# A change to a kernel

A Trainium2 kernel in Tile. Each change is traced through the code before it is run; then its result is given, and at the end why.

## The inputs

From the reference program:

~~~python
kernel_name = 'mk_adj_preln_d4_adj_256_f066d0'
~~~

The reference program's inputs, by name, type and shape:

~~~text
x: float32 [128, 64, 256]
adj: float32 [64, 64]
L0_gnn_Wg0: float32 [256, 256]
L0_gnn_bg0: float32 [256]
L0_gnn_Wg1: float32 [256, 256]
L0_gnn_bg1: float32 [256]
L0_gnn_Wih: float32 [4, 1024, 256]
L0_gnn_Whh: float32 [4, 1024, 256]
L0_gnn_bih: float32 [4, 1024]
L0_gnn_bhh: float32 [4, 1024]
L1_gnn_W1: float32 [512, 256]
L1_gnn_b1: float32 [512]
L1_gnn_g1: float32 [512]
L1_gnn_be1: float32 [512]
L1_gnn_W2: float32 [256, 512]
L1_gnn_b2: float32 [256]
L1_gnn_g2: float32 [256]
L1_gnn_be2: float32 [256]
L2_gnn_W: float32 [3, 256, 256]
L2_gnn_bias: float32 [256]
L3_gnn_Wqkv: float32 [256, 768]
L3_gnn_Wo: float32 [256, 256]
~~~

## The kernel

This version passes the check below. Parts that the changes do not touch are left out, as marked.

~~~python
from contextlib import ExitStack
import concourse.bass as bass
import concourse.tile as tile
from concourse import mybir
from concourse.bass import ts
from concourse.masks import make_identity
from concourse._compat import with_exitstack
F32 = mybir.dt.float32
AF = mybir.ActivationFunctionType
ALU = mybir.AluOpType
AX = mybir.AxisListType
P = 128
EPS = 1e-5
NEG = -1e30
@with_exitstack
def kernel_body(ctx: ExitStack, tc: tile.TileContext, a: dict, out: bass.AP):
    nc = tc.nc
    x = a["x"]
    B, T, D = x.shape
    NT = B * T
    KC = D // P
    SUP = 512
    NS = NT // SUP
    Q = SUP // P
# ... lines 25 to 27 left out
    SG = GRP // SUP
    H1 = a["W1T"].shape[1]
    HC = H1 // P
# ... lines 31 to 33 left out
    assert T == 64 and D == 256 and NT % GRP == 0
# ... lines 35 to 38 left out
    const = ctx.enter_context(tc.tile_pool(name="const", bufs=1))
    lns = ctx.enter_context(tc.tile_pool(name="lns", bufs=3))
    dram = ctx.enter_context(tc.tile_pool(name="dram", bufs=1, space=bass.MemoryType.DRAM))
    hpool = ctx.enter_context(tc.tile_pool(name="hpool", bufs=1))
    sums_of = ctx.enter_context(tc.tile_pool(name="sums_of", bufs=1, reuse_waits="tile"))
    lstm = ExitStack()
    lwb = lstm.enter_context(tc.tile_pool(name="lwb", bufs=1))
    def other_end(name, bufs):
        scope = ExitStack()
        return scope, scope.enter_context(tc.tile_pool(name=name, bufs=bufs, side="right"))
    last, hlast = other_end("hlast", 1)
    odd_weights, lwa = other_end("lwa", 1)
    graph_weights, first = other_end("first", 1)
    banks = {}
    def new_banks(**n):
        for scope, _ in reversed(list(banks.values())):
            scope.close()
        banks.clear()
        for name, bufs in n.items():
            scope = ExitStack()
            banks[name] = scope, scope.enter_context(tc.tile_pool(
                name=name, bufs=bufs, space=bass.MemoryType.PSUM, reuse_waits="tile"))
    def bank(pool="psum"):
        return banks[pool][1].tile([P, 512], F32, tag="ps", name="ps")
    new_banks(psum=8)
    def load_const(name, src, shape, pool=const, queue=nc.sync):
        t = pool.tile(shape, F32, tag=name, name=name)
        queue.dma_start(t, src)
        return t
    def row_bcast(name, src, n, pool=const, queue=nc.sync):
        return load_const(name, bass.AP(tensor=src.tensor, offset=src.offset, ap=[[0, P], [1, n]]),
                          [P, n], pool, queue)
    def weight(name, src, pool=const, queue=nc.sync):
        k, m = src.shape
        return load_const(name, src.rearrange("(c p) m -> p c m", p=P), [P, k // P, m], pool, queue)
    ident = const.tile([P, P], F32, tag="ident", name="ident")
    make_identity(nc, ident)
    ones = first.tile([P, P], F32, tag="ones", name="ones")
# ... lines 77 to 82 stand in the diff
        for r in range(0, P, T):
            nc.scalar.dma_start(t[r : r + T, r : r + T], src)
        return t
    adjT_bd = block_diag("adjT_bd", a["adjT"])
    adj_bd = block_diag("adj_bd", a["adj"])
    bg0 = row_bcast("bg0", a["bg0"], D, first, nc.scalar)
    warm = const.tile([P, 1], F32, tag="warm", name="warm")
    nc.scalar.activation(warm, mhalf[:, 0:1], AF.Relu)
    con = {}
    def more_constants():
        con["wg1p"] = weight("wg1p", a["Wg1"], first)
        con["wg1"] = first.tile([P, 7, P], F32, tag="wg1", name="wg1")
        for o in range(2):
            for c in range(2):
                nc.gpsimd.tensor_copy(con["wg1"][:, 2 * o + c, :], con["wg1p"][:, c, ts(o, P)])
        con["bg1"] = load_const("bg1", a["bg1"], [P, KC], first)
        con["bih"] = load_const("bih", a["bih"], [P, NL, NM])
        con["bhh"] = load_const("bhh", a["bhh"], [P, NL, NM])
        con["bn1"] = load_const("bn1", a["bn1"], [P, 3, HC])
        con["bn2"] = load_const("bn2", a["bn2"], [P, 3, KC])
        con["w1"] = hlast.tile([P, 7, 2, P], F32, tag="w1", name="w1")
        for o in range(2):
            for c in range(2):
                nc.sync.dma_start(con["w1"][:, 2 * o + c], a["W1T"].rearrange(
                    "(c p) (g o m) -> o c p g m", c=2, p=P, o=2, m=P)[o, c])
    lbias = const.tile([P, NL, NM], F32, tag="lbias", name="lbias")
    rs_col = const.tile([P, 1], F32, tag="rs_col", name="rs_col")
    rsb = first.tile([P, D], F32, tag="rsb", name="rsb")
    rs_row = first.tile([P, P], F32, tag="rs_row", name="rs_row")
    ahT = const.tile([P, P], F32, tag="ahT", name="ahT")
    deg = const.tile([P, 4], F32, tag="deg", name="deg")
    parts = first.tile([P, 4, P], F32, tag="parts", name="parts")
    parts_d = dram.tile([P, 4, P], F32, tag="parts_d", name="parts_d")
    def row_sums():
        nc.vector.reduce_sum(rs_col, adj_bd, axis=AX.X)
        nc.vector.tensor_scalar_mul(rsb, bg0, rs_col)
        ps = bank()
        nc.tensor.matmul(ps[:, :P], ones, adjT_bd, start=True, stop=True)
        nc.vector.tensor_copy(rs_row, ps[:, :P])
    def adjacencies():
        nc.vector.tensor_add(lbias, con["bih"], con["bhh"])
# ... lines 124 to 135 left out
    def degrees_root():
        nc.gpsimd.tensor_tensor(deg[:, 3:4], deg[:, 0:1], mhalf[:, 0:1], ALU.pow)
# ... lines 138 to 151 left out
    def normalize(dd):
        ps = bank()
        nc.tensor.matmul(ps[:, :P], ones, dd, start=True, stop=True)
        nc.vector.scalar_tensor_tensor(ahT, ahT, deg[:, 3:4], ps[:, :P], op0=ALU.mult, op1=ALU.mult)
    def bcast_q(t):
        return t[:, None, :].to_broadcast([P, Q, t.shape[1]])
    def norm_of(pool, src):
        st = pool.tile([P, Q, 6], F32, tag="ln_st", name="ln_st")
        mv = pool.tile([P, Q, 2], F32, tag="ln_mv", name="ln_mv")
        rn = pool.tile([P, 2, Q], F32, tag="ln_rn", name="ln_rn")
        for q in range(Q):
            nc.vector.bn_stats(st[:, q, :], src[:, q, :])
            nc.vector.bn_aggr(mv[:, q, :], st[:, q, :])
        nc.vector.tensor_scalar_add(rn[:, 0, :], mv[:, :, 1], EPS)
        nc.gpsimd.tensor_tensor(rn[:, 0, :], rn[:, 0, :], mhalf[:, :Q], ALU.pow)
        nc.vector.scalar_tensor_tensor(rn[:, 1, :], mv[:, :, 0], -1.0, rn[:, 0, :],
                                       op0=ALU.mult, op1=ALU.mult)
        return rn
    def normalize_relu(h, src, rn):
        for q in range(Q):
            nc.scalar.activation(h[:, q, :], src[:, q, :], AF.Relu,
                                 bias=rn[:, 1, q : q + 1], scale=rn[:, 0, q : q + 1])
    def layernorm_relu(pool, src, tag="ln_h", bufs=None):
        rn = norm_of(pool, src)
        h = pool.tile([P, Q, D], F32, tag=tag, name=tag, bufs=bufs)
        normalize_relu(h, src, rn)
        return h
    def aggregate(pool, h, mT, tag, bufs=None):
        g = pool.tile([P, KC, SUP], F32, tag=tag, name=tag, bufs=bufs)
        for c in range(KC):
            p_ = bank()
# ... lines 183 to 186 left out
    def to_token_major(src, add, dst):
        for q2 in range(0, Q, 2):
            p_ = bank().rearrange("p (q d) -> p q d", q=2)
            for q in range(2):
                for c in range(KC):
                    nc.tensor.transpose(p_[:, q, ts(c, P)], src(c, q2 + q), ident)
            nc.vector.tensor_add(dst[:, q2 : q2 + 2, :], add[:, q2 : q2 + 2, :], p_)
    hT = [(hpool if g < NG - 1 else hlast).tile([P, KC, GRP], F32, tag=f"hT{g}", name=f"hT{g}")
          for g in range(NG)]
    def place(s):
        return hbuf[s // SG], (s % SG) * SUP
# ... lines 198 to 203 left out
    def pipelined(gens, skew, live=()):
        gens, live, r = list(gens), list(live), 0
        while gens or live:
            if gens and r % skew == 0:
                live.insert(0, gens.pop(0))
            live = [g for g in live if next(g, "end") != "end"]
# ... lines 210 to 212 left out
    OF = (None, A11, A12, S4, A22, S1, S2, S3)
    def load_lstm(src, tag, pool):
        w = pool.tile([P, 7, 4, P], F32, tag=tag, name=tag)
        v = src.rearrange("(c p) (g h m) -> h c p g m", p=P, g=4, m=P)
# ... lines 217 to 227 left out
    ROUND, HALF = 10.0, SUP // 2
    with tc.tile_pool(name="pa", bufs=2) as pa, tc.tile_pool(name="pax", bufs=3) as pax:
        events, wih0, made = [], [], []
        def graph_part(s):
            t0, v = ROUND * s, {}
            def at(t, fn, *args):
                events.append((t0 + t, len(events), fn, args))
            def load():
                v["xt"] = pax.tile([P, Q, D], F32, tag="xt", name="xt")
                for part in ([slice(q, q + 1) for q in range(Q)] if s < 2 else [slice(0, Q)]):
                    nc.sync.dma_start(v["xt"][:, part, :], x_r[s, :, part, :])
            def new_norm():
                v["st"] = pa.tile([P, Q, 6], F32, tag="ln_st", name="ln_st", bufs=3)
                v["mv"] = pa.tile([P, Q, 2], F32, tag="ln_mv", name="ln_mv", bufs=3)
                v["rn"] = pa.tile([P, 2, Q], F32, tag="ln_rn", name="ln_rn", bufs=3)
                v["h"] = pa.tile([P, Q, D], F32, tag="ln_h", name="ln_h")
            def stats(q):
                nc.vector.bn_stats(v["st"][:, q, :], v["xt"][:, q, :])
                nc.vector.bn_aggr(v["mv"][:, q, :], v["st"][:, q, :])
            def root(qs):
                rn = v["rn"][:, 0, qs]
                nc.vector.tensor_scalar_add(rn, v["mv"][:, qs, 1], EPS)
                nc.gpsimd.tensor_tensor(rn, rn, mhalf[:, : qs.stop - qs.start], ALU.pow)
            def shift(qs):
                nc.vector.scalar_tensor_tensor(v["rn"][:, 1, qs], v["mv"][:, qs, 0], -1.0,
                                               v["rn"][:, 0, qs], op0=ALU.mult, op1=ALU.mult)
            def relu(q):
                nc.scalar.activation(v["h"][:, q, :], v["xt"][:, q, :], AF.Relu,
                                     bias=v["rn"][:, 1, q : q + 1], scale=v["rn"][:, 0, q : q + 1])
            def aggregate0(g, h, c):
                if c == 0:
                    v[g] = pa.tile([P, KC, SUP], F32, tag=g, name=g)
                p_ = v["p", g, c] = bank()
# ... lines 261 to 281 left out
            def sums(k):
                if k == 0:
                    v["t"] = pa.tile([P, 4, HALF], F32, tag="t", name="t")
                t = v["t"]
                nc.gpsimd.tensor_sub(t[:, k], *((g_(0, 1), g_(0, 0)), (g_(1, 1), t[:, 0]),
                                                (g_(1, 1), g_(0, 1)), (g_(1, 0), t[:, 1]))[k])
            def product(name, j):
                new = ("q", name) not in v
                if new:
                    v["q", name] = bank()[:, :HALF]
                x_ = (g_(0, 0), g_(1, 0), g_(1, 1), *(v["t"][:, k] for k in (3, 0, 1, 2)))[j - 1]
                nc.tensor.matmul(v["q", name], con["wg1"][:, OF[j], :], x_, start=new,
                                 stop=(name, j) in (("a", 4), ("b", 3), ("c", 2)), skip_group_check=True)
# ... lines 295 to 301 left out
            def add(o, n, name):
                h2 = v["h2"][:, o, ts(n, HALF)]
                nc.vector.tensor_add(h2, h2, v["q", name])
# ... lines 305 to 337 left out
            late, end = 0, s == NS - 1
# ... lines 339 to 391 left out
        for _, _, fn, args in sorted(events, key=lambda e: e[:2]):
# ... lines 393 to 395 left out
    pb, front = [], ExitStack()
    def zslot(s, c):
        g, c0 = place(s)
        return g[:, c, c0 : c0 + SUP] if c < KC else zb[s][:, c - KC, :]
    def yslot(s, o):
        n, c = {(0, 0): (0, 0), (1, 1): (0, 1), (1, 0): (1, 1), (0, 1): (1, 0)}[s % 2, o]
        return zslot(s - s % 2 + n, c)
    firsts = [{} for _ in range(NS)]
    class First:
        def __init__(self, s, pool="psum"):
            self.s, self.v, self.pool = s, firsts[s], pool
        def load(self):
            self.v["xt"] = pb[0].tile([P, Q, D], F32, tag="xt", name="xt")
# ... lines 409 to 420 left out
                nc.vector.tensor_add(v["xt"][:, qs], v["xt"][:, qs], v["T", k])
# ... lines 422 to 425 left out
            nc.gpsimd.tensor_add(v["xt"][:, qs], v["xt"][:, qs], v["h"][:, qs])
        def store(self):
            nc.sync.dma_start(x1d[self.s], self.v["xt"])
        def stats(self, q):
            v = self.v
            if q == 0:
                v["st"] = lns.tile([P, Q, 6], F32, tag="ln_st", name="ln_st")
                v["mv"] = lns.tile([P, Q, 2], F32, tag="ln_mv", name="ln_mv")
                v["rn"] = lns.tile([P, 2, Q], F32, tag="ln_rn", name="ln_rn")
            nc.vector.bn_stats(v["st"][:, q, :], v["xt"][:, q, :])
            nc.vector.bn_aggr(v["mv"][:, q, :], v["st"][:, q, :])
# ... lines 437 to 442 left out
        def relu(self, q):
            v = self.v
            nc.scalar.activation(v["h"][:, q, :], v["xt"][:, q, :], AF.Relu,
                                 bias=v["rn"][:, 1, q : q + 1], scale=v["rn"][:, 0, q : q + 1])
# ... lines 447 to 456 left out
    lg = lstm.enter_context(tc.tile_pool(name="lg", bufs=1, reuse_waits="tile"))
    lh1 = lstm.enter_context(tc.tile_pool(name="lh1", bufs=1, reuse_waits="tile"))
    even_state = ExitStack()
    lh0 = even_state.enter_context(tc.tile_pool(name="lh0", bufs=1, reuse_waits="tile"))
    events = []
    def at(t, fn, *args):
        events.append((t, len(events), fn, args))
# ... lines 464 to 479 left out
    def input_sums(st, j):
        b = [[cols(blk, c, st["p"], j) for c in range(KC)] for blk in st["blk"]]
        t = st["tx"] = []
        for k in range(4):
            t.append(wide(lg.tile([P, 512], F32, tag=f"tx{k}", name="tx")[:, : st["N"]]))
# ... lines 485 to 497 left out
    def state_sums(st, engine):
        N = st["N"]
# ... lines 500 to 503 left out
        yield engine.tensor_sub(h[:, 1, 0], h[:, 1, 1], h[:, 1, 0])
        yield engine.tensor_sub(t[:, 2, :N], h[:, 0, 1], t[:, 1, :N])
    def gate(t0, st, j, l, w, gi, fn):
        N = st["N"]
        blk, r = st["blk"], {}
        wih, whh = w
        def product(bank_, k):
            if bank_ not in r:
                r[bank_] = bank()
            first_ = (bank_, k) in (("a", 1), ("b", 5), ("c", 2))
            p_, tx = r[bank_], st["tx"]
            x_ = (cols(blk[0], 0, st["p"], j), cols(blk[0], 1, st["p"], j),
                  cols(blk[1], 1, st["p"], j), *(tx[i] if i < len(tx) else None for i in (3, 0, 1, 2)))[k - 1]
            nc.tensor.matmul(wide(p_[:, :N]), wih[0][:, OF[k], gi, :], x_,
                             start=first_, stop=(j == 0), skip_group_check=True)
            if j:
                h, th = st["h"], st["th"]
                h_ = (h[:, 0, 0, :N], h[:, 0, 1, :N], h[:, 1, 1, :N], th[:, 2, :N], th[:, 0, :N],
                      th[:, 1, :N], h[:, 1, 0, :N])[k - 1]
                nc.tensor.matmul(p_[:, :N], whh[0][:, OF[k], gi, :], h_,
                                 start=False, stop=True, skip_group_check=True)
        def slot(n, hc):
            return r["G"][:, n, hc, :N]
        def new():
            r["G"] = lg.tile([P, 2, KC, 512], F32, tag="gate", name="gate", bufs=5)
        def act(n, hc, bank_=None):
            m = gi * KC + hc
            to = r["G"][:, :, hc, :N] if n is None else slot(n, hc)
            nc.scalar.activation(to, r[bank_][:, :N] if bank_ else to, fn,
                                 bias=lbias[:, l, m : m + 1])
        def add(n, hc, bank_):
            nc.vector.tensor_add(slot(n, hc), slot(n, hc), r[bank_][:, :N])
        def copy(op, n, hc, bank_):
            op(slot(n, hc), r[bank_][:, :N])
        at(t0 - 0.01, new)
        for k, (bank_, pr) in {0: ("c", 2), 1: ("a", 1), 3: ("b", 5), 5: ("a", 6), 9: ("a", 7),
                               11: ("b", 3), 13: ("a", 4)}.items():
            at(t0 + k, product, bank_, pr)
        at(t0 + 2, copy, nc.scalar.copy, 0, 0, "a")
        at(t0 + 3.1, add, 0, 0, "c")
        at(t0 + 4, copy, nc.vector.tensor_copy, 1, 1, "b")
        at(t0 + 6, copy, nc.scalar.copy, 1, 0, "a")
        at(t0 + 10, add, 1, 1, "a")
        at(t0 + 11, act, 1, 1)
        at(t0 + 12, add, 1, 0, "b")
        at(t0 + 13.2, act, None, 0)
        at(t0 + 14.2, act, 0, 1, "a")
        return r, t0 + 15
    def both(fn, st, *tiles):
        def one(n):
            fn(*((t["G"] if isinstance(t, dict) and "G" in t else st["c"])[:, n, :, : st["N"]]
# ... lines 555 to 558 left out
    def step(t0, st, j, last, l, w, short_next):
        p = st["p"]
        u = 1 / 1.72 if j else 1 / 0.86
        sums = input_sums(st, j)
        for k in (-0.7, 0.1, 6.3, 7.1):
            at(t0 + k, next, sums)
        g, end, t = {}, {}, t0
        for name, gi, fn in GATES:
            if j or name != "f":
                g[name], end[name] = gate(t, st, j, l, w, gi, fn)
                t += 7
        if j == 0:
            def new_cell():
                st["c"] = st["pool"].tile([P, 2, KC, 512], F32, tag="cell", name="cell")
            e = end["g"]
# ... lines 574 to 579 left out
        else:
# ... lines 581 to 584 left out
            e, when, h_at = end["f"], (0, 6 * u, 11 * u), t + 8.6
# ... lines 586 to 589 left out
            for n in range(2):
                at(end["g"] + 0.1 * n, mul, n)
# ... lines 592 to 598 left out
        if not last:
            sums = state_sums(st, nc.vector if j else nc.gpsimd)
            for k in range(4):
                at(h_at + 1.6 + k * 0.8, next, sums)
        return t
    wt = {l: ([], []) for l in range(NL)}
    def load(l, which):
        src, tag = (a["WihT"], "wih") if which == 0 else (a["WhhT"], "whh")
        wt[l][which].append(load_lstm(src[l], tag, lwb if which or l % 2 else lwa))
    t = 0.0
    wt[0][0].append(wih0[0])
# ... lines 610 to 629 left out
    def make_room():
        even_state.close()
        odd_weights.close()
        pb.append(front.enter_context(tc.tile_pool(name="pb", bufs=3, side="right",
                                                   reuse_waits="tile")))
    def ag_sums(i, k, engine=nc.gpsimd):
        (b11, b21), (b12, b22) = ([firsts[2 * i + n]["ag"][:, c, :] for c in range(KC)]
# ... lines 637 to 642 left out
        engine.tensor_sub(*((t1, b12, b11), (t2, b22, t1), (b12, b22, b12), (t4, b21, t2))[k])
    def begin(s, t_load, t_turn=None, t_stats=None, t_relu=None, t_agg=None):
# ... lines 645 to 650 left out
        def stats():
            for q in range(Q):
                f.stats(q)
            f.root()
        def relus():
            for q in range(Q):
                f.relu(q)
        def aggs():
            for c in range(KC):
                f.agg(c)
                f.agged(c, nc.vector.tensor_copy)
        for when, fn in ((t_load, f.load), (t_turn, turned), (t_stats, stats), (t_relu, relus), (t_agg, aggs)):
            if when:
                at(t + when, fn)
    at(t + 8.4, make_room)
    begin(0, 10.5, 12.5, 12.6, 16.5, 28.3)
    begin(1, 11.5, 18.8, 18.9, 22.7, 30)
    begin(2, 13, 22.9, 23.0, 27.2)
    begin(3, 17, 30.6, 36.1)
    begin(4, 23)
    for k in range(4):
        at(t + 35.3 + 0.1 * k, ag_sums, 0, k, nc.vector)
    for _, _, fn, args in sorted(events, key=lambda e: e[:2]):
        fn(*args)
    lstm.close()
    def bn_coeffs(pool, co, stats, c0, c1, prm, name):
        n = c1 - c0
        mv = pool.tile([P, n, 2], F32, tag=f"{name}mv{c0}", name=f"{name}mv")
        for c in range(n):
            nc.vector.bn_aggr(mv[:, c, :], stats[:, c0 + c, :, :].rearrange("p s k -> p (s k)"))
        scale, shift, v = (co[:, k, c0:c1] for k in range(3))
        nc.vector.tensor_scalar_add(v, mv[:, :, 1], EPS)
        nc.gpsimd.tensor_tensor(v, v, mhalf[:, :n], ALU.pow)
# ... lines 684 to 689 stand in the diff
    hbuf = [spare.tile([P, KC, GRP], F32, tag="hS", name="hS"), *hT]
    with tc.tile_pool(name="pz", bufs=1, reuse_waits="tile") as pz:
        w2 = pz.tile([P, 7, 2, P], F32, tag="w2", name="w2")
        for o in range(2):
            for c in range(2):
                nc.sync.dma_start(w2[:, 2 * o + c], a["W2T"].rearrange(
                    "(k c p) (o m) -> o c p k m", c=2, p=P, m=P)[o, c])
        zb = [pz.tile([P, HC - KC, SUP], F32, tag=f"z{s}", name=f"z{s}") for s in range(NS)]
        st1 = pz.tile([P, HC, NS, 6], F32, tag="st1", name="st1")
        st2 = pz.tile([P, KC, NS, 6], F32, tag="st2", name="st2")
        for k in range(4):
# ... lines 701 to 706 stand in the diff
        def half(i, g):
            t0, r = GATE * (2 * i + g), {}
            z = {(n, o): zslot(2 * i + n, 2 * g + o) for n in range(2) for o in range(2)}
            def product(name, j):
                new = name not in r
                if new:
                    r[name] = bank("gates")
                (b11, b21), (b12, b22) = ([firsts[2 * i + n]["ag"][:, c, :] for c in range(KC)]
                                          for n in range(2))
                t1, t2, t4 = firsts[0]["t"]
                x_ = (b11, b21, b22, t4, t1, t2, b12)[j - 1]
                nc.tensor.matmul(r[name], con["w1"][:, OF[j], g, :], x_, start=new,
                                 stop=(name, j) in (("a", 4), ("b", 3), ("c", 2)), skip_group_check=True)
            def evict(n, o, name):
                m = 2 * g + o
                nc.scalar.activation(z[n, o], r[name], AF.Identity, bias=con["bn1"][:, 0, m : m + 1])
            def add(n, o, name):
# ... lines 724 to 741 stand in the diff
            for k, t in enumerate((-4.3, 0.9, 2.2, 3.5) if i else ()):
                at(GATE * 2 * i + t, ag_sums, i, k, nc.vector if i == NS // 2 - 1 else nc.gpsimd)
        for s in range(2, NS):
            f, t0 = First(s, "rest"), GATE * s
            for c in range(KC):
                at(t0 - 2 * GATE + (2.58, 7.8)[c], f.agg, c)
                at(t0 - 2 * GATE + (3.6, 8.8)[c], f.agged, c)
            t2 = t0 - 3 * GATE
            for q in range(Q if s > 2 else 0):
                at(t2 + 7.1 + 0.6 * q, f.relu, q)
            if s <= 3:
                continue
            if s > 4:
                at(t0 - 6 * GATE + 9.2, f.load)
            t1 = t0 - 4 * GATE
            for k in range(2):
                at(t1 + 5.19 + 0.02 * k, f.turn, k)
                at(t1 + 6.3 + 0.6 * k, f.turned, k)
                at(t1 + 7.0 + 1.3 * k, f.added, k)
            at(t1 + 8.3, f.store)
# ... lines 762 to 770 stand in the diff
        adj4 = load_const("adj4", parts_d, [P, 4, P], late)
        adj3, smask = adj4[:, 0:3, :], adj4[:, 3, :]
        wl2 = [weight(f"wl2_{k}", a["W"][k], late) for k in range(3)]
        bl2 = row_bcast("bl2", a["bias"], D, late)
        wqk = late.tile([P, KC, D], F32, tag="wqk", name="wqk")
        aqk = late.tile([P, 7, P], F32, tag="aqk", name="aqk")
# ... lines 777 to 856 stand in the diff
            p_ = bank().rearrange("p (d c) -> p d c", d=KC)
            for d in range(KC):
                for c in range(KC):
                    nc.tensor.transpose(p_[:, d, ts(c, P)], wqkv[:, c, ts(k * KC + d, P)], ident)
            nc.scalar.copy(wT[:, k * KC : (k + 1) * KC, :], p_)
        def weight_product(left, right, to):
            p_ = bank().rearrange("p (c m) -> p c m", c=KC)
            for c in range(KC):
                for d in range(KC):
                    nc.tensor.matmul(p_[:, c, :], wT[:, left * KC + d, ts(c, P)], right[:, d, :],
                                     start=(d == 0), stop=(d == KC - 1))
            nc.scalar.copy(to, p_)
        weight_product(0, wT[:, KC : 2 * KC, :], wqk)
        for o in range(2):
            for c in range(2):
                nc.gpsimd.tensor_copy(aqk[:, 2 * o + c, :], wqk[:, c, ts(o, P)])
        weight_sums(aqk)
    PERIOD, HALF = 52.5, SUP // 2
    NP = NS // 2
    with tc.tile_pool(name="pc", bufs=2, reuse_waits="tile") as pc, \
            tc.tile_pool(name="pc1", bufs=1, reuse_waits="tile") as pc1:
        events = []
        def rest(s, at, only_pair, t_T, t_n, t_G, t_W, t_h, t_QH, t_S, t_soft, t_E, t_O, end):
            first_, v = s == 0, {}
            y = [yslot(s, c) for c in range(KC)]
            def two(p_):
                return p_.rearrange("p (q d) -> p q d", q=2)
            def q2s(k):
                return slice(2 * k, 2 * k + 2)
            def load():
                v["x1"] = pc.tile([P, Q, D], F32, tag="x1", name="x1")
                nc.sync.dma_start(v["x1"], x1d[s])
            def affine(c):
                nc.vector.tensor_scalar(y[c], y[c], co2[:, 0, c : c + 1], co2[:, 1, c : c + 1],
                                        op0=ALU.mult, op1=ALU.add)
            def turn(k):
                if k == 0:
                    v["x2"] = pc.tile([P, Q, D], F32, tag="x2", name="x2", bufs=3)
                v["T"] = two(bank())
# ... lines 896 to 900 left out
            def norm(src, tag, halves, t_rows, t_relu):
                def new():
                    v["st"] = pc.tile([P, Q, 6], F32, tag="ln_st", name="ln_st", bufs=4)
                    v["mv"] = pc.tile([P, Q, 2], F32, tag="ln_mv", name="ln_mv", bufs=4)
                    v["rn"] = pc.tile([P, 2, Q], F32, tag="ln_rn", name="ln_rn", bufs=4)
                    v[tag] = pc.tile([P, Q, D], F32, tag=tag, name=tag)
                def stats(q):
                    nc.vector.bn_stats(v["st"][:, q, :], v[src][:, q, :])
                    nc.vector.bn_aggr(v["mv"][:, q, :], v["st"][:, q, :])
                def root(qs):
                    rn = v["rn"][:, 0, qs]
                    nc.vector.tensor_scalar_add(rn, v["mv"][:, qs, 1], EPS)
                    nc.gpsimd.tensor_tensor(rn, rn, mhalf[:, : qs.stop - qs.start], ALU.pow)
                def shift(qs):
                    nc.vector.scalar_tensor_tensor(v["rn"][:, 1, qs], v["mv"][:, qs, 0], -1.0,
                                                   v["rn"][:, 0, qs], op0=ALU.mult, op1=ALU.mult)
                def relu(q):
                    nc.scalar.activation(v[tag][:, q, :], v[src][:, q, :], AF.Relu,
                                         bias=v["rn"][:, 1, q : q + 1], scale=v["rn"][:, 0, q : q + 1])
                at(t_rows[0] - 0.01, new)
                for q in range(Q):
                    at(t_rows[q // 2] + 0.6 * (q % 2), stats, q)
                for k, qs in enumerate((q2s(0), q2s(1)) if halves else (slice(0, Q),)):
                    at(t_relu[k] - 1.5, root, qs)
                    at(t_relu[k] - 0.1, shift, qs)
                    for q in range(qs.start, qs.stop):
                        at(t_relu[k] + 0.6 * (q - qs.start), relu, q)
            def biased(q):
                nc.gpsimd.tensor_add(v["x2"][:, q, :], v["x2"][:, q, :], bl2)
            def graphs3(c, k):
                if "ag" not in v:
                    v["ag"] = pc.tile([P, KC, 3, SUP], F32, tag="ag3", name="ag3")
                half = [bank()[:, : 6 * T].rearrange("p (q k n) -> p q k n", q=2, k=3)
                        for _ in range(2)]
# ... lines 935 to 939 left out
                for b in range(2):
                    copy = nc.vector.tensor_copy if b else nc.scalar.copy
                    to = v["ag"][:, c, :, 2 * k * P : (2 * k + 2) * P]
                    copy(to.rearrange("p k (q n) -> p q k n", q=2)[:, :, :, b * T : (b + 1) * T], half[b])
            def weigh(k, q):
                if q == 0:
                    v["W"] = two(bank())
# ... lines 947 to 950 left out
            def weighed(k):
                if k == 0:
                    v["x3"] = pc.tile([P, Q, D], F32, tag="x3", name="x3", bufs=4)
                nc.vector.tensor_add(v["x3"][:, q2s(k)], v["x2"][:, q2s(k)], v["W"])
            def h3(c):
                if c == 0:
                    v["h3T"] = pc.tile([P, KC, SUP], F32, tag="h3T", name="h3T")
                p_ = bank()
# ... lines 959 to 974 left out
            def qproduct(name, j):
                new = ("q", name) not in v
                if new:
                    v["q", name] = bank()[:, :HALF]
                if "qk" not in v:
                    v["qk"] = pc1.tile([P, KC, SUP], F32, tag="qk", name="qk")
                x_ = (b_(0, 0), b_(1, 0), b_(1, 1), *(v["t"][:, k] for k in (4, 1, 2, 3)))[j - 1]
                nc.tensor.matmul(v["q", name], aqk[:, OF[j], :], x_, start=new,
                                 stop=(name, j) in (("a", 4), ("b", 3), ("c", 2)), skip_group_check=True)
# ... lines 984 to 987 left out
            def qdirect(o):
                if o == 0:
                    v["qk"] = pc1.tile([P, KC, SUP], F32, tag="qk", name="qk")
                p_ = bank()
# ... lines 992 to 995 left out
            def hv(q):
                if q == 0:
                    v["hw"] = pc.tile([P, Q, D], F32, tag="hw", name="hw")
                if q % 2 == 0:
                    v["H"] = two(bank())
# ... lines 1001 to 1005 left out
            def scores():
                v["S"] = bank()
# ... lines 1008 to 1011 left out
            def masked():
                v["sc"] = pc1.tile([P, Q, P], F32, tag="sc", name="sc")
                nc.vector.scalar_tensor_tensor(v["sc"], v["S"].rearrange("p (q n) -> p q n", q=Q),
                                               D ** -0.5, bcast_q(smask), op0=ALU.mult, op1=ALU.add)
# ... lines 1016 to 1018 left out
            def exps(q):
                nc.scalar.activation(v["sc"][:, q, :], v["sc"][:, q, :], AF.Exp,
                                     bias=v["mx"][:, 0, q : q + 1], accum_out=v["mx"][:, 1, q : q + 1])
            def turn_e(qs):
                if qs.start == 0:
                    v["eT"] = pc1.tile([P, SUP], F32, tag="eT", name="eT")
                v["E"] = bank()
# ... lines 1026 to 1031 left out
            def attend(k):
                v["O", k] = two(bank())
# ... lines 1034 to 1105 left out
        for i in range(NP):
            t0, first_, end = PERIOD * i, i == 0, i == NP - 1
            def at(t, fn, *args, t0=t0):
                events.append((t0 + t, len(events), fn, args))
# ... lines 1110 to 1116 left out
        for _, _, fn, args in sorted(events, key=lambda e: e[:2]):
# ... lines 1118 to 1152 left out
~~~

## The check

Each version is built for the chip and then run in the instruction-level simulator with its race detector on. The run must end, and the outputs must be finite and agree with the reference within bounds. A version can fail by a data race, a semaphore race, a deadlock, NaN or inf, wrong values, a read of memory that it has not written, or a refusal by the build. The simulator fills memory that was never written with NaN and refuses most reads of bytes that still belong to an earlier tile. Tile gives a tile its slot at its first write; tiles of one tag take their slots in the order in which the code first writes them, while other ready work may be reordered; a deadlock over slots is found when the kernel is built.

## Change 1, to the kernel above

~~~diff
--- before.py
+++ after.py
@@ -77,6 +77,8 @@
     nc.gpsimd.memset(ones, 1.0)
     mhalf = const.tile([P, 8], F32, tag="mhalf", name="mhalf")
     nc.gpsimd.memset(mhalf, -0.5)
+    eps = const.tile([P, 1], F32, tag="eps", name="eps")
+    nc.gpsimd.memset(eps, EPS)
     def block_diag(name, src):
         t = first.tile([P, P], F32, tag=name, name=name)
         nc.vector.memset(t, 0.0)
@@ -684,6 +686,15 @@
         nc.vector.tensor_mul(scale, v, prm[:, 1, c0:c1])
         nc.vector.tensor_mul(shift, mv[:, :, 0], scale)
         nc.vector.tensor_sub(shift, prm[:, 2, c0:c1], shift)
+    def bn_coeffs1(c):
+        mv = lns.tile([P, 2], F32, tag=f"bn1mv{c}", name="bn1mv", bufs=1)
+        nc.vector.bn_aggr(mv, st1[:, c, :, :].rearrange("p s k -> p (s k)"))
+        scale, shift, v = (co1[:, k, c : c + 1] for k in range(3))
+        nc.gpsimd.tensor_add(v, mv[:, 1:2], eps)
+        nc.gpsimd.tensor_tensor(v, v, mhalf[:, :1], ALU.pow)
+        nc.gpsimd.tensor_mul(scale, v, con["bn1"][:, 1, c : c + 1])
+        nc.gpsimd.tensor_mul(shift, mv[:, 0:1], scale)
+        nc.gpsimd.tensor_sub(shift, con["bn1"][:, 2, c : c + 1], shift)
     co1 = const.tile([P, 3, HC], F32, tag="co1", name="co1")
     co2 = const.tile([P, 3, KC], F32, tag="co2", name="co2")
     spare = ctx.enter_context(tc.tile_pool(name="spare", bufs=1, reuse_waits="tile"))
@@ -701,6 +712,7 @@
             weight_sum(w2, k)
         new_banks(gates=5, rest=3)
         GATE = 8.7
+        B = GATE * (NS - 2)
         events = []
         def at(t, fn, *args):
             events.append((t, len(events), fn, args))
@@ -724,18 +736,30 @@
                 nc.vector.tensor_add(z[n, o], z[n, o], r[name])
             def stats(n, o):
                 nc.vector.bn_stats(st1[:, 2 * g + o, 2 * i + n, :], z[n, o])
-            for t, name, j in ((0, "c", 2), (1.72, "a", 1), (3.46, "b", 5), (4.32, "a", 6),
-                               (6.07, "b", 3), (6.93, "a", 7), (GATE + 0.86, "a", 4)):
+            end = i == NS // 2 - 1
+            if end:
+                t0 = B + 6.02 * g
+            late_a = 6.02 if g else 6.9
+            for t, name, j in (((0, "c", 2), (1.72, "a", 1), (2.58, "b", 5), (3.44, "a", 6), (4.3, "b", 3),
+                                (5.16, "a", 7), (late_a, "a", 4)) if end else
+                               ((0, "c", 2), (1.72, "a", 1), (3.46, "b", 5), (4.32, "a", 6),
+                                (6.07, "b", 3), (6.93, "a", 7), (GATE + 0.86, "a", 4))):
                 at(t0 + t, product, name, j)
-            for t, fn, n, o, name in ((2.75, evict, 0, 0, "a"), (3.5, add, 0, 0, "c"),
-                                      (4.5, evict, 1, 1, "b"), (5.35, evict, 1, 0, "a"),
-                                      (7.1, add, 1, 0, "b"), (7.95, add, 1, 1, "a"),
-                                      (GATE + 1.9, evict, 0, 1, "a")):
+            for t, fn, n, o, name in (((2.6, evict, 0, 0, "a"), (3.3, add, 0, 0, "c"),
+                                       (3.45, evict, 1, 1, "b"), (4.35, evict, 1, 0, "a"),
+                                       (5.2, add, 1, 0, "b"), (6.02, add, 1, 1, "a"),
+                                       (late_a + 0.9, evict, 0, 1, "a")) if end else
+                                      ((2.75, evict, 0, 0, "a"), (3.5, add, 0, 0, "c"),
+                                       (4.5, evict, 1, 1, "b"), (5.35, evict, 1, 0, "a"),
+                                       (7.1, add, 1, 0, "b"), (7.95, add, 1, 1, "a"),
+                                       (GATE + 1.9, evict, 0, 1, "a"))):
                 at(t0 + t, fn, n, o, name)
-            for t, n, o in ((5.5, 0, 0), (9.0, 1, 0), (9.7, 1, 1), (GATE + 2.9, 0, 1)):
+            for t, n, o in (((4.0, 0, 0), (7.3, 1, 0), (8.1 - 0.2 * g, 1, 1), (8.6, 0, 1)) if end else
+                            ((5.5, 0, 0), (9.0, 1, 0), (9.7, 1, 1), (GATE + 2.9, 0, 1))):
                 at(t0 + t, stats, n, o)
-            if i == NS // 2 - 1:
-                at(t0 + GATE + 3, bn_coeffs, lns, co1, st1, 2 * g, 2 * g + 2, con["bn1"], "bn1")
+            if end:
+                at(t0 + (7.9 if g else 7.35), bn_coeffs1, 2 * g)
+                at(t0 + 9.2, bn_coeffs1, 2 * g + 1)
         for i in range(NS // 2):
             for g in range(2):
                 half(i, g)
@@ -762,9 +786,120 @@
             for q in range(Q):
                 at(t2 + (1.7, 2.3, 4.2, 4.8)[q], f.stats, q)
             at(t2 + 5.4, f.root)
-        for _, _, fn, args in sorted(events, key=lambda e: e[:2]):
-            fn(*args)
-        new_banks(psum=8)
+        tp, early = [], []
+        def second_product(i):
+            slot = 1.72
+            t0 = B + 10.32 + slot * (7.0 * i - 1.5 if i > 1 else (-1, 5.5)[i])
+            tt, banks = {}, {}
+            def z(n, c):
+                return zslot(2 * i + n, c)
+            def relu(n, c, shared=False):
+                if shared:
+                    nc.vector.tensor_scalar(z(n, c), z(n, c), co1[:, 0, c : c + 1],
+                                            co1[:, 1, c : c + 1], op0=ALU.mult, op1=ALU.add)
+                    nc.vector.tensor_scalar_max(z(n, c), z(n, c), 0.0)
+                else:
+                    nc.scalar.activation(z(n, c), z(n, c), AF.Relu, bias=co1[:, 1, c : c + 1],
+                                         scale=co1[:, 0, c : c + 1])
+            def sum_of(name, k):
+                if name == "T1" and k == 0 and i < 2:
+                    if i == 0 and not early:
+                        e = pb[0].tile([P, Q, D], F32, tag="xt", name="early")
+                        early.append(e.rearrange("p (n q) d -> p n (q d)", n=2))
+                    return early[0][:, i]
+                if name not in tt:
+                    tt[name] = tp[0].tile([P, 2, SUP], F32, tag=name, name=name)
+                return tt[name][:, k]
+            def sums(name, k, engine):
+                b11, b21, b12, b22 = (z(n, 2 * k + c) for n in range(2) for c in range(2))
+                if name == "T1":
+                    engine.tensor_sub(sum_of("T1", k), b12, b11)
+                elif name == "T3":
+                    engine.tensor_sub(b12, b22, b12)
+                elif name == "T2":
+                    engine.tensor_add(sum_of("T2", k), b12, b11)
+                else:
+                    engine.tensor_sub(sum_of("T4", k), b21, sum_of("T2", k))
+            def product(name, j, ks=(0, 1)):
+                new = name not in banks
+                if new:
+                    banks[name] = bank("gates" if i % 2 else "rest")
+                for k in ks:
+                    x_ = (z(0, 2 * k), z(0, 2 * k + 1), z(1, 2 * k + 1), sum_of("T4", k) if j == 4 else None,
+                          sum_of("T1", k) if j == 5 else None, sum_of("T2", k) if j == 6 else None,
+                          z(1, 2 * k))[j - 1]
+                    nc.tensor.matmul(banks[name], w2[:, OF[j], k, :], x_, start=(new and k == 0),
+                                     stop=(k == 1), skip_group_check=True)
+            def evict(to, o, name):
+                nc.scalar.activation(to, banks[name], AF.Identity, bias=con["bn2"][:, 0, o : o + 1])
+            def add(to, src, name):
+                nc.vector.tensor_add(to, src, banks[name])
+            def y(n, o):
+                return yslot(2 * i + n, o)
+            def stats(n, o):
+                nc.vector.bn_stats(st2[:, o, 2 * i + n, :], y(n, o))
+            def at(t, fn, *args):
+                events.append((t0 + slot * t, len(events), fn, args))
+            def at_us(t, fn, *args):
+                events.append((B + t, len(events), fn, args))
+            if i < 2:
+                for t, name, j in (((12.9, "a", 1), (13.76, "b", 5), (14.6, "c", 2)) if i == 0 else
+                                   ((15.5, "a", 1), (16.3, "c", 2), (17.2, "b", 5))):
+                    at_us(t, product, name, j, (0,))
+                for t, n, c in (((11.0, 0, 0), (11.8, 1, 0), (13.0, 0, 1), (17.0, 0, 2), (17.6, 0, 3),
+                                 (18.5, 1, 2), (19.3, 1, 3)) if i == 0 else
+                                ((14.4, 0, 0), (15.2, 0, 1), (16.0, 1, 0), (20.9, 0, 3), (21.6, 0, 2),
+                                 (23.5, 1, 2), (24.3, 1, 1), (25.1, 1, 3))):
+                    at_us(t, relu, n, c)
+                if i == 0:
+                    at_us(17.4, relu, 1, 1, True)
+                for t, name, k in (((12.6, "T1", 0), (18.4, "T3", 0), (19.0, "T2", 0), (19.6, "T1", 1),
+                                    (20.2, "T3", 1), (20.8, "T2", 1), (21.4, "T4", 0), (22.0, "T4", 1))
+                                   if i == 0 else
+                                   ((16.7, "T1", 0), (24.9, "T3", 0), (25.5, "T2", 0), (26.1, "T4", 0))):
+                    at_us(t, sums, name, k, nc.vector)
+                if i == 1:
+                    for t, name in ((24.3, "T1"), (25.9, "T3"), (27.2, "T2"), (28.5, "T4")):
+                        at_us(t, sums, name, 1, nc.gpsimd)
+                for t, name, j in (((18.06, "a", 1), (18.92, "c", 2), (19.78, "b", 5)) if i == 0 else
+                                   ((22.4, "c", 2), (23.2, "a", 1), (25.8, "b", 5))):
+                    at_us(t, product, name, j, (1,))
+                at_us((20.1, 24.2)[i], evict, y(0, 0), 0, "a")
+                at_us((20.85, 25.3)[i], add, y(0, 0), y(0, 0), "c")
+                at_us((22.6, 26.6)[i], stats, 0, 0)
+                at_us((22.1, 26.8)[i], evict, y(1, 1), 1, "b")
+                at_us((22.8, 30.1)[i], lambda: evict(sum_of("T2", 0), 0, "a"))
+                at(7 if i == 0 else 5, product, "a", 6)
+            else:
+                for k, (n, c) in enumerate(((0, 1), (0, 3), (0, 0), (0, 2), (1, 0), (1, 2), (1, 1), (1, 3))):
+                    at(-4 + 0.5 * k if i == 2 else (-6.3, -5.8, -5.3, -4.4, -3.9, -3.4, -2.4, -1.9)[k],
+                       relu, n, c)
+                for k, engine in enumerate((nc.vector, nc.gpsimd)):
+                    for name, t in (("T1", -0.7 if i == 2 else -2.8), ("T3", 0.1), ("T2", 0.6), ("T4", 1.6)):
+                        at(t, sums, name, k, engine)
+                for t, name, j in ((0, "c", 2), (1, "a", 1), (3, "b", 5), (5, "a", 6)):
+                    at(t, product, name, j)
+                at(2.2, evict, y(0, 0), 0, "a")
+                at(3.1, add, y(0, 0), y(0, 0), "c")
+                at(3.6, stats, 0, 0)
+                at(4, evict, y(1, 1), 1, "b")
+                at(6, lambda: evict(sum_of("T2", 0), 0, "a"))
+            for t, name, j in ((9, "a", 7), (11, "b", 3), (13, "a", 4)):
+                at(t, product, name, j)
+            at(10, lambda: add(y(1, 1), y(1, 1), "a"))
+            at(10.5, stats, 1, 1)
+            at(12, lambda: add(y(1, 0), sum_of("T2", 0), "b"))
+            at(12.5, stats, 1, 0)
+            at(14.2, lambda: evict(y(0, 1), 1, "a"))
+            at(15, stats, 0, 1)
+        def emit(until):
+            now = [e for e in events if e[0] < until]
+            events[:] = [e for e in events if e[0] >= until]
+            for _, _, fn, args in sorted(now, key=lambda e: e[:2]):
+                fn(*args)
+        for i in range(NS // 2):
+            second_product(i)
+        emit(B + 18.0)
         front.close()
         last.close()
         late = ctx.enter_context(tc.tile_pool(name="late", bufs=1, side="right", reuse_waits="tile"))
@@ -777,80 +912,10 @@
         wvo = late.tile([P, KC, D], F32, tag="wvo", name="wvo")
         wqkv = weight("wqkv", a["Wqkv"], late)
         wo = weight("wo", a["Wo"], late)
-        events = []
-        def second_product(i, tp):
-            t0 = 7.0 * i
-            tt, banks = {}, {}
-            def z(n, c):
-                return zslot(2 * i + n, c)
-            def relu(n, c):
-                if i == 0 and n == 1 and c % 2 == 0:
-                    nc.vector.tensor_scalar(z(n, c), z(n, c), co1[:, 0, c : c + 1],
-                                            co1[:, 1, c : c + 1], op0=ALU.mult, op1=ALU.add)
-                    nc.vector.tensor_scalar_max(z(n, c), z(n, c), 0.0)
-                else:
-                    nc.scalar.activation(z(n, c), z(n, c), AF.Relu, bias=co1[:, 1, c : c + 1],
-                                         scale=co1[:, 0, c : c + 1])
-            def sums(name, k, engine):
-                if name != "T3" and name not in tt:
-                    tt[name] = tp.tile([P, 2, SUP], F32, tag=name, name=name)
-                b11, b21, b12, b22 = (z(n, 2 * k + c) for n in range(2) for c in range(2))
-                if name == "T1":
-                    engine.tensor_sub(tt["T1"][:, k], b12, b11)
-                elif name == "T2":
-                    engine.tensor_sub(tt["T2"][:, k], b22, tt["T1"][:, k])
-                elif name == "T3":
-                    engine.tensor_sub(b12, b22, b12)
-                else:
-                    engine.tensor_sub(tt["T4"][:, k], b21, tt["T2"][:, k])
-            def product(name, j, ks=(0, 1)):
-                new = name not in banks
-                if new:
-                    banks[name] = bank()
-                for k in ks:
-                    x_ = (z(0, 2 * k), z(0, 2 * k + 1), z(1, 2 * k + 1),
-                          *(tt[v][:, k] if v in tt else None for v in ("T4", "T1", "T2")),
-                          z(1, 2 * k))[j - 1]
-                    nc.tensor.matmul(banks[name], w2[:, OF[j], k, :], x_, start=(new and k == 0),
-                                     stop=(k == 1), skip_group_check=True)
-            def evict(to, o, name):
-                nc.scalar.activation(to, banks[name], AF.Identity, bias=con["bn2"][:, 0, o : o + 1])
-            def add(to, src, name):
-                nc.vector.tensor_add(to, src, banks[name])
-            def y(n, o):
-                return yslot(2 * i + n, o)
-            def stats(n, o):
-                nc.vector.bn_stats(st2[:, o, 2 * i + n, :], y(n, o))
-            def at(t, fn, *args):
-                events.append((t0 + t, len(events), fn, args))
-            for k, (n, c) in enumerate(((0, 1), (0, 0), (0, 3), (0, 2), (1, 0), (1, 2), (1, 1), (1, 3))):
-                at((-6.3, -5.8, -5.3, -4.4, -3.9, -3.4, -2.4, -1.9)[k], relu, n, c)
-            for k, engine in enumerate((nc.vector, nc.gpsimd if i else nc.vector)):
-                for name, t in (("T1", -2.8), ("T2", 0.1), ("T3", 0.6), ("T4", 1.6)):
-                    at(t, sums, name, k, engine)
-            for t, name, j in ((0, "c", 2), (1, "a", 1), (3, "b", 5), (5, "a", 6), (9, "a", 7),
-                               (11, "b", 3), (13, "a", 4)):
-                if i == 0 and t < 2:
-                    at(t, product, name, j, (0,))
-                    at(t + 1.1, product, name, j, (1,))
-                else:
-                    at(t, product, name, j)
-            at(2.2, lambda: evict(y(0, 0), 0, "a"))
-            at(3.1, lambda: add(y(0, 0), y(0, 0), "c"))
-            at(3.6, stats, 0, 0)
-            at(4, lambda: evict(y(1, 1), 1, "b"))
-            at(6, lambda: evict(tt["T2"][:, 0], 0, "a"))
-            at(10, lambda: add(y(1, 1), y(1, 1), "a"))
-            at(10.5, stats, 1, 1)
-            at(12, lambda: add(y(1, 0), tt["T2"][:, 0], "b"))
-            at(12.5, stats, 1, 0)
-            at(14.2, lambda: evict(y(0, 1), 1, "a"))
-            at(15, stats, 0, 1)
-        with tc.tile_pool(name="tp", bufs=2, reuse_waits="tile") as tp:
-            for i in range(NS // 2):
-                second_product(i, tp)
-            for _, _, fn, args in sorted(events, key=lambda e: e[:2]):
-                fn(*args)
+        with tc.tile_pool(name="tp", bufs=2, reuse_waits="tile") as tp_:
+            tp.append(tp_)
+            emit(1e9)
+        new_banks(psum=8)
         bn_coeffs(lns, co2, st2, 0, KC, con["bn2"], "bn2")
         wT = late.tile([P, 3 * KC, D], F32, tag="wT", name="wT")
         for k in range(3):
~~~

### Trace

1. Hunks in order.
- `eps`: a new [P,1] const tile, memset by gpsimd.
- `bn_coeffs1(c)`: a per-channel version on gpsimd. It reads `st1[:, c]`, `eps`, `mhalf` and `con["bn1"]`, and writes `co1[:, :, c]`. Tags are `bn1mv{c}`, bufs=1.
- `B = GATE * (NS - 2)`: a time origin.
- `half`: new event times for the last `i`, and coefficients per channel.
- `second_product`: moved before `front.close()`. It uses banks `rest` (3) and `gates` (5), an `early` tile from `pb[0]` tag `xt`, then `tp` tags T1, T2, T4. T2 is now `b12 + b11` after T3. Events are sorted in two batches by `emit`.
- `new_banks(psum=8)`: moved after the second product.

2. `bn_coeffs1` operands. All are SBUF, so gpsimd may take them. `eps` is written by its memset near the start. `nc.gpsimd.tensor_add(v, mv[:, 1:2], eps)` has three [P,1] shapes. `scale, shift, v` are planes 0, 1, 2 of `co1`, as in `bn_coeffs`. Two consecutive Pool instructions stay within the same partitions, so the cross-core warning about Pool does not bite, and Tile adds waits by access anyway. Closed.

3. Are the coefficients computed after all their stats? Last `i`, g=0: stats for o=0 come at 4.0 and 7.3, the coefficient at 7.35. Stats for o=1 come at 8.1 and 8.6, the coefficient at 9.2. For g=1 the offsets are 4.0 and 7.3 against 7.9, then 7.9 and 8.6 against 9.2. The order holds. In absolute time, c=0 is at B+7.35, c=1 at B+9.2, c=2 at B+13.92 and c=3 at B+15.22. The first relus are c0 at 11.0, c1 at 13.0, c2 at 17.0 and c3 at 17.6. Each follows its coefficient.

4. Last `i` of `half`, bank "a". In the old order, products 1, 6, 7 go in, `add 1,1 "a"` reads at 7.95, and product 4 comes only at GATE+0.86, before `evict 0,1`. So z(1,1) must exclude product 4. New g=0: product 7 at 5.16, add at 6.02, product 4 at 6.9, evict at 7.8. Correct. New g=1: `late_a = 6.02`, so product 4 has time t0+6.02, and `(6.02, add, 1, 1, "a")` has the very same time. The tie goes to `len(events)`, and the product loop registers before the add loop. Product 4 is therefore issued before the add, and Tile's dependency makes the add read a+product 4. z(1,1) of g=1 comes out wrong but finite. This is a fault of values.

5. Do the new T2 algebra and its order hold? T3 gives b12' = b22 − b12, and T2 = b12' + b11 = b22 − (b12 − b11), the old T2. T4 = b21 − T2. Product 7 reads z(1,2k), which is b12'. For i=0 k=0: T1 12.6, T3 18.4, T2 19.0, T4 21.4. Relu (1,1) at 17.4 precedes T3. For k=1: T1 19.6, T3 20.2, T2 20.8, T4 22.0, with relus at 17.0, 18.5, 19.3 and 17.6. The sums are in order among themselves.

6. Do the products of i=0 follow their sums? "a",1 k0 at 12.9 follows relu (0,0) at 11.0. "b",5 k0 at 13.76 follows T1 at 12.6. "c",2 k0 at 14.6 follows relu (0,1) at 13.0. For k=1, 18.06, 18.92 and 19.78 follow 17.0, 17.6 and 19.6.
Product "a",6 goes through `at(7 if i == 0 else 5, product, "a", 6)`. For i=0, `t0 = B + 10.32 + 1.72 * (-1)` = B+8.60. The inner `at` gives B+8.60+1.72·7 = B+8.60+12.04 = B+20.64. It runs with `ks=(0, 1)`, so it reads `sum_of("T2", 0)` and `sum_of("T2", 1)`. T2 k=0 was issued at B+19.0, but T2 k=1 is issued at B+20.8, after the matmul. Both are past 18.0, so both lie in the same `emit(1e9)` batch and no batch limit swaps them.

7. Does anything else write T2[:,1] before that? `sum_of` makes the tile `tp[0].tile([P, 2, SUP], F32, tag=name)`, first written by T2 k=0 at 19.0 over plane 0 only. The only other writer, `evict(sum_of("T2", 0), ...)`, touches plane 0 at 22.8. i=1 starts T2 at 25.5 in its own tile. So the k=1 matmul is traced before any write of plane 1. A dependency follows program order, so the later T2 write waits on this read, not the reverse. The matmul reads bytes its tile has never written, in space that closed pools such as the LSTM's probably used before. This happens on every schedule.

8. For i=1: `t0` = B+10.32+9.46 = B+19.78, and product "a",6 is at 28.38. T2 k0 is at 25.5 and k1 at 27.2, both before. For i≥2, T2 at 0.6 precedes product 6 at 5. Only i=0 breaks.

9. Is `early` used after `front.close()`? T1 k0 for i=0 is written at 12.6 and read at 13.76. For i=1 it is written at 16.7 and read at 17.2. All are before 18.0. Later "b",5 calls of i=0 and i=1 have ks=(1,), so `sum_of("T1", 1)` is in tp. The tuple in `product` calls `sum_of` only for its own j. `tp[0]` is first needed at 19.0, after `tp.append`. The last `half` events end at B+15.22, so `con["w1"]` in `hlast` is done before `last.close()`.

10. In-place evictions for i=0: y(0,0) is z(0,0), written at 20.1 after T2 k0 (19.0) read it. y(1,1) is z(0,1), written at 22.1 after T4 k0 (21.4). Both close.

11. PSUM slots: i=0 holds three `rest` banks. i=2 starts "c" at B+31.82. The last i=0 product, "a",4, is at 8.60+22.36 = 30.96, ahead on the PE queue, and its evict at 33.02 does not depend on i=2. No cycle shows. `new_banks(psum=8)` comes after the last second-product user.

12. Weighing. Two faults stand. The tie in step 4 gives finite wrong values, which only the final comparison would show. Step 7 is a certain read of unwritten tile bytes by a matmul, which the simulator meets at the read itself, in reused space where it refuses the read. If the space happened to be untouched, it would hold the NaN fill instead. The forecast is a read of memory that was never written or still belongs to an earlier tile.

Verdict before the run: it reads memory that it has not written, or goes out of bounds (chance of passing: 3 in 100).

### Result

The version read memory that it had not written, or went out of bounds.

~~~text
RuntimeError: Attempt to read data for sbuf tensor T2_6722 (id: 660) accessed memory that's potentially conflicting with
  - cell_4545 (line 574, id: 460)
  - h_5195 (line 497, id: 514)
  - xt_6358 (line 410, id: 629)
~~~

## Trying a fix

Steps 6 and 7 found it: `T2_6722` is that tile; `cell_4545`, `h_5195` and `xt_6358` are earlier owners of its bytes. Also mended: step 4's tie, and pair 1's `evict` into `y(0, 0)` at 24.2, before T2 reads that slot, `z(0, 0)`, at 25.5.

~~~diff
--- before.py
+++ after.py
@@ -740,5 +740,5 @@
             if end:
                 t0 = B + 6.02 * g
-            late_a = 6.02 if g else 6.9
+            late_a = 6.1 if g else 6.9
             for t, name, j in (((0, "c", 2), (1.72, "a", 1), (2.58, "b", 5), (3.44, "a", 6), (4.3, "b", 3),
                                 (5.16, "a", 7), (late_a, "a", 4)) if end else
@@ -865,10 +865,10 @@
                                    ((22.4, "c", 2), (23.2, "a", 1), (25.8, "b", 5))):
                     at_us(t, product, name, j, (1,))
-                at_us((20.1, 24.2)[i], evict, y(0, 0), 0, "a")
-                at_us((20.85, 25.3)[i], add, y(0, 0), y(0, 0), "c")
+                at_us((20.1, 25.6)[i], evict, y(0, 0), 0, "a")
+                at_us((20.85, 26.2)[i], add, y(0, 0), y(0, 0), "c")
                 at_us((22.6, 26.6)[i], stats, 0, 0)
                 at_us((22.1, 26.8)[i], evict, y(1, 1), 1, "b")
                 at_us((22.8, 30.1)[i], lambda: evict(sum_of("T2", 0), 0, "a"))
-                at(7 if i == 0 else 5, product, "a", 6)
+                at(7.2 if i == 0 else 5, product, "a", 6)
             else:
                 for k, (n, c) in enumerate(((0, 1), (0, 3), (0, 0), (0, 2), (1, 0), (1, 2), (1, 1), (1, 3))):
~~~

Product 6 of pair 0 moves to B+20.984, after T2's second plane at 20.8 and before the evict at 22.8. Pair 1 evicts at 25.6, adds at 26.2 and takes statistics at 26.6, all before product 6 at 28.38. Product 4 for g=1 follows its add. No tile or bank is added. The remaining risk is a value or slot fault beyond the old stop, perhaps in left-out lines, so a pass is likely but not certain. Chance of passing: 85 in 100.

The patched version passed the check.

The pass confirms that the read of the unwritten plane is gone in the simulator; the patched version was not run on a chip. The patch cures the fault: at B+20.984 product 6 stands behind the sums that write both planes of T2, so Tile has a write to order it after. On the event scale it moves 0.344 later. No run tested the `late_a` and pair 1 edits alone, so their need rests on the code.

## Why change 1 failed

A tile plane must be written, in issue order, before it is read. Sorting puts events in program order, and Tile can make a read wait only for a write that comes before it. Before the change, one loop wrote both T2 planes at offset 0.1 and product 6 came at 5 on the same scale.

The other two places fall under a second rule: a value that is still needed must be read before its place is overwritten or added to. Before the change T2 was formed from `b22` and T1, so it did not read `b11` itself; the new `b12 + b11` does. Product 4 came only at `GATE + 0.86`, well after the add at 7.95.

A chip would be harmed: by the code, the early matmul would add w2 times leftover data to bank "a" before the right plane existed, giving wrong sums (not run).

The trace in hindsight. The forecast was right. Steps 6 and 7 decided it, and the result bears out that the space had earlier owners. Step 8, "Only i=0 breaks", holds for the order of T2 against product 6, the only thing that step compares. Step 10 checked in-place evictions for i=0 alone and so missed pair 1's, where the evict at 24.2 and the add at 25.3 both came before 25.5. Step 12, "Two faults stand", is therefore false: by the code three did. The patched version moves that evict and add to 25.6 and 26.2, and `late_a = 6.1` removes the tie of step 4. The failing run stopped before the final comparison, the check that would show either fault of values.

To carry over. When a time-sorted event list is rebuilt, compare each consumer with each plane's producer on one scale, for every loop index. Compare in-place overwrites with the last reader too, and resolve ties by registration order.
